# A change to a kernel

A Trainium2 kernel in Tile. Each change is traced through the code before it is run; then its result is given, and at the end why.

## The inputs

The reference program's inputs, by name, type and shape:

~~~text
x: float32 [512, 512]
src: int32 [16896]
dst: int32 [16896]
edge_type_2: int32 [16896]
L0_gnn_Wq: float32 [512, 512]
L0_gnn_bq: float32 [512]
L0_gnn_Wk: float32 [512, 512]
L0_gnn_bk: float32 [512]
L0_gnn_Wv: float32 [512, 512]
L0_gnn_bv: float32 [512]
L0_gnn_Wo: float32 [512, 512]
L0_gnn_bo: float32 [512]
L0_gnn_W1: float32 [512, 1024]
L0_gnn_b1: float32 [1024]
L0_gnn_W2: float32 [1024, 512]
L0_gnn_b2: float32 [512]
L0_gnn_g1: float32 [512]
L0_gnn_be1: float32 [512]
L0_gnn_g2: float32 [512]
L0_gnn_be2: float32 [512]
L1_gnn_lin_W: float32 [512, 512]
L1_gnn_lin_b: float32 [512]
L1_gnn_lin_a: float32 [512]
L1_gnn_conv_W1: float32 [2, 512, 512]
L1_gnn_conv_b1: float32 [2, 512]
L1_gnn_conv_a: float32 [2]
L1_gnn_conv_W2: float32 [2, 512, 512]
L1_gnn_conv_b2: float32 [2, 512]
L1_gnn_bn_gamma: float32 [2, 512]
L1_gnn_bn_beta: float32 [2, 512]
L2_gnn_W: float32 [512, 512]
L2_gnn_b: float32 [512]
L3_gnn_basis1: float32 [30, 512, 512]
L3_gnn_att1: float32 [2, 30]
L3_gnn_gate_w1: float32 [2, 512, 1]
L3_gnn_root1: float32 [512, 512]
L3_gnn_bias1: float32 [512]
L3_gnn_basis2: float32 [30, 512, 512]
L3_gnn_att2: float32 [2, 30]
L3_gnn_gate_w2: float32 [2, 512, 1]
L3_gnn_root2: float32 [512, 512]
L3_gnn_bias2: float32 [512]
~~~

## The kernel

This version passes the check below.

~~~python
from contextlib import ExitStack
import concourse.bass as bass
import concourse.tile as tile
from concourse import mybir
from concourse.masks import make_identity
from concourse._compat import with_exitstack
F32 = mybir.dt.float32
F16 = mybir.dt.float16
I32 = mybir.dt.int32
F32R = mybir.dt.float32r
AF = mybir.ActivationFunctionType
ALU = mybir.AluOpType
AX = mybir.AxisListType
P = 128
N = 512
D = 512
T = N // P
E = 16896
NCH = E // P
H = 8
HD = D // H
NB = 30
KB = NB * T
RB = 4
G = 16
FEW = 4095
LESS = 2.0 ** -12
MARGIN = 2
SIGNED = (14, 27, 27, 27)
AHEAD = 4
EPS = 1e-5
SLOPE = 0.01
HALF = 1984 * LESS
ROUND = 1.5 * 2.0 ** 23
BQ, BK, B1, CB1, CB2, GAM, BET, GW1, GW2, NCOL = 0, 4, 8, 16, 24, 32, 40, 48, 56, 64
CA, AT1, AT2, NSC = 0, 2, 62, 122
ROWS = ["bv", "bo", "g1", "be1", "b2", "g2", "be2", "lin_b", "lin_a", "l2_b", "bias1", "bias2"]
class Stream:
    def __init__(self, loads, ahead):
        self.loads, self.tiles, self.at, self.ahead = loads, [], 0, ahead
        self.start(ahead)
    def start(self, upto):
        while len(self.tiles) < min(upto, len(self.loads)):
            self.tiles.append(self.loads[len(self.tiles)]())
    def take(self):
        self.at += 1
        self.start(self.at + self.ahead - 1)
        return self.tiles[self.at - 1]
@with_exitstack
def gnn_kernel(ctx: ExitStack, tc: tile.TileContext, out: bass.AP, a: dict):
    nc = tc.nc
    const = ctx.enter_context(tc.tile_pool(name="const", bufs=1))
    small = ctx.enter_context(tc.tile_pool(name="small", bufs=2))
    work = ctx.enter_context(tc.tile_pool(name="work", bufs=1))
    wpool = ctx.enter_context(tc.tile_pool(name="w", bufs=3))
    rpool = ctx.enter_context(tc.tile_pool(name="rows", bufs=5))
    spool = ctx.enter_context(tc.tile_pool(name="sums", bufs=2))
    bpool = ctx.enter_context(tc.tile_pool(name="basis", bufs=AHEAD))
    pbas = ctx.enter_context(tc.tile_pool(name="pbas", bufs=1, space=bass.MemoryType.PSUM))
    edges = ExitStack()
    psum = [edges.enter_context(tc.tile_pool(name="psum", bufs=1, space=bass.MemoryType.PSUM))]
    turn = [["ao", "ao", "ps"], 0]
    def bank(tag):
        return psum[-1].tile([P, 512], F32, tag=tag, name=tag, bufs={"cnt": 2, "ao": 2, "ps": 1, "acc": 4, "pr": 2, "pg": 1}[tag])
    def ps():
        turn[1] += 1
        return bank(turn[0][turn[1] % len(turn[0])])
    def big(tag):
        return work.tile([P, T, 512], F32, tag=tag, name="big" + tag)
    def nat(ap):
        return ap.rearrange("(k p) f -> p k f", p=P)
    ep = edges.enter_context(tc.tile_pool(name="edges", bufs=1))
    op = edges.enter_context(tc.tile_pool(name="onehot", bufs=6))
    raw = ExitStack()
    rp = raw.enter_context(tc.tile_pool(name="raw", bufs=1))
    idx = rp.tile([P, 3, P], I32, name="idx")
    idx2 = rp.tile([NCH - P, 3, P], I32, name="idx2")
    for i, name in enumerate(("dst", "src", "edge_type_2")):
        nc.sync.dma_start(idx[:, i, :], a[name][0:P * P].rearrange("(c p) -> c p", p=P))
        nc.sync.dma_start(idx2[:, i, :], a[name][P * P:E].rearrange("(c p) -> c p", p=P))
    x = const.tile([P, T, D], F32, name="x")
    nc.scalar.dma_start(x, nat(a["x"]))
    cols = const.tile([P, NCOL], F32, name="cols")
    nc.gpsimd.dma_start(cols, a["cols"])
    scal = const.tile([P, NSC], F32, name="scal")
    nc.gpsimd.dma_start(scal, a["scal"].to_broadcast([P, NSC]))
    ident = const.tile([P, P], F32, name="ident")
    make_identity(nc, ident)
    it = rp.tile([P, N], I32, name="it")
    nc.gpsimd.iota(it, pattern=[[1, N]], base=0, channel_multiplier=0)
    Bc = [const.tile([P, T, N], F32, name=f"Bc{r}") for r in range(2)]
    zero = ep.tile([P, 512], F16, name="zero")
    nc.gpsimd.memset(zero, 0.0)
    def w_load(ap, queue=nc.gpsimd):
        def load():
            t = wpool.tile([P, T, 512], F32, tag="w", name="w")
            queue.dma_start(t, nat(ap))
            return t
        return load
    weights = Stream(
        [w_load(a[n], nc.sync) for n in ("Wq", "Wk", "Wv")] + [w_load(a["Wo"])]
        + [w_load(a["W1"][:, 512 * i:512 * i + 512]) for i in range(2)]
        + [w_load(a["W2"][512 * i:512 * i + 512, :]) for i in range(2)]
        + [w_load(a["lin_WT"])]
        + [w_load(a[n][l]) for l in range(2) for n in ("conv_W1T", "conv_W2T")]
        + [w_load(a[n]) for n in ("l2_W", "root1", "root2")],
        2,
    )
    def row_load(i):
        def load():
            t = rpool.tile([P, 512], F32, tag="row", name="row")
            nc.gpsimd.dma_start(t, a["rows"][i:i + 1, :].to_broadcast([P, 512]))
            return t
        return load
    rows = Stream([row_load(i) for i in range(len(ROWS))], 4)
    def basis_load(l, n, g):
        def load():
            t = bpool.tile([KB, RB, 512], F32, tag="basis", name="basis")
            of = a[f"basis{l + 1}"].rearrange("b (q n j g) o -> (b q) n j g o", q=T, j=4, g=RB)
            nc.sync.dma_start(t, of[:, n, :, g, :])
            return t
        return load
    bases = Stream([basis_load(l, n, g) for l in range(2) for n in range(P // G) for g in range(RB)], 0)
    bases.ahead = AHEAD
    dram = ctx.enter_context(tc.tile_pool(name="dram", bufs=1, space=bass.MemoryType.DRAM))
    summed = [dram.tile([P // G, P, 512], F32, name=f"summed{l}") for l in range(2)]
    wide = [const.tile([P, 64], F32, name=f"wide{l}") for l in range(2)]
    sums = []
    def basis_step(n=1):
        for _ in range(n):
            if bases.at == 2 * P // RB:
                return
            l, at = divmod(bases.at, P // RB)
            t = bases.take()
            n, g = divmod(at, RB)
            if g == 0:
                sums[:] = [pbas.tile([P, 512], F32, tag="bas", name="bas")]
            for j in range(4):
                tc.keep_in_program_order(nc.tensor.matmul(
                    sums[0][32 * j:32 * j + 32, :], lhsT=wide[l][:KB, 24 - 8 * g:56 - 8 * g],
                    rhs=t[:, j, :], start=(g == 0), stop=(g == RB - 1)))
            if g == RB - 1:
                o = spool.tile([P, 512], F32, tag="sums", name="sums")
                nc.scalar.copy(o, sums[0])
                nc.scalar.dma_start(summed[l][n], o)
    def wrel_load(l, r):
        def load():
            t = late.tile([P, T, 512], F32, tag="wrel", name="wrel", bufs=2)
            of = summed[l].rearrange("n (x m) o -> (n x) m o", m=2 * T)
            nc.gpsimd.dma_start(t, of[:, T * r:T * r + T, :])
            return t
        return load
    eps = const.tile([P, 1], F32, name="eps")
    nc.vector.memset(eps, EPS)
    ones = const.tile([P, 1], F32, name="ones")
    nc.vector.memset(ones, 1.0)
    def select():
        vi = rp.tile([P, NB], I32, name="vi")
        nc.gpsimd.iota(vi, pattern=[[-T, NB]], base=0, channel_multiplier=1)
        qi = rp.tile([P, T], I32, name="qi")
        nc.gpsimd.iota(qi, pattern=[[1, T]], base=0, channel_multiplier=0)
        v = rp.tile([P, NB], F32, name="v")
        nc.vector.tensor_copy(v, vi)
        q4 = rp.tile([P, T], F32, name="q4")
        nc.vector.tensor_copy(q4, qi)
        low = rp.tile([P, NB], F32, name="low")
        nc.vector.tensor_scalar(low, v, 0.0, None, op0=ALU.is_ge)
        sel = rp.tile([P, NB], F32, name="sel")
        nc.vector.scalar_tensor_tensor(sel, v, float(T - 1), low, op0=ALU.is_le, op1=ALU.mult)
        pick = rp.tile([P, 5, NB], F32, name="pick")
        nc.vector.tensor_mul(pick[:, 0, :], v, sel)
        att = scal[:, AT1:AT1 + 4 * NB].rearrange("p (x b) -> p x b", b=NB)
        nc.vector.tensor_mul(pick[:, 1:5, :], att, sel[:, None, :].to_broadcast([P, 4, NB]))
        got = rp.tile([P, 5], F32, name="got")
        nc.vector.tensor_reduce(got, pick, AX.X, ALU.add)
        isq = rp.tile([P, T], F32, name="isq")
        nc.vector.tensor_scalar(isq, q4, got[:, 0:1], None, op0=ALU.is_equal)
        for l in range(2):
            nc.gpsimd.memset(wide[l], 0.0)
            for r in range(2):
                at = 1 + 2 * l + r
                nc.vector.tensor_scalar(wide[l][:, 24 + T * r:24 + T * r + T], isq, got[:, at:at + 1], None,
                                        op0=ALU.mult)
    def product(p, pairs):
        for i, (lhsT, rhs) in enumerate(pairs):
            nc.tensor.matmul(p, lhsT=lhsT, rhs=rhs, start=(i == 0), stop=(i == len(pairs) - 1))
    def ts(i):
        return slice(i * P, (i + 1) * P)
    def flip(src, s, dst=None):
        p = ps()
        for k in range(T):
            nc.tensor.transpose(p[:, ts(k)], src[:, s, ts(k)], ident)
        p = p.rearrange("q (k n) -> q k n", k=T)
        if dst is None:
            return p
        nc.scalar.copy(dst[:, :, ts(s)], p)
    def stat(name, n=1):
        return small.tile([P, n], F32, name=name, bufs=3)
    def stats(v):
        st = stat("st", 6)
        nc.vector.bn_stats(st, v)
        mv = stat("mv", 2)
        nc.vector.bn_aggr(mv, st)
        sd = stat("sd")
        nc.scalar.activation(sd, mv[:, 1:2], AF.Sqrt, bias=eps)
        rstd = stat("rstd")
        nc.vector.reciprocal(rstd, sd)
        return mv[:, 0:1], rstd
    def norm_relu(to, v):
        mean, rstd = stats(v)
        nm = stat("nm")
        nc.vector.tensor_scalar(nm, mean, rstd, -1.0, op0=ALU.mult, op1=ALU.mult)
        nc.scalar.activation(to, v, AF.Relu, bias=nm, scale=rstd)
    def norm_affine(v, g, b):
        mean, rstd = stats(v)
        nc.vector.scalar_tensor_tensor(v, v, mean, g, op0=ALU.subtract, op1=ALU.mult)
        nc.vector.scalar_tensor_tensor(v, v, rstd, b, op0=ALU.mult, op1=ALU.add)
    Cl = const.tile([P, T, N], F32, name="Cl")
    mask = const.tile([P, T, N], F16, name="mask")
    deg = const.tile([P, T], F32, name="deg")
    share = NCH // T
    span = [(max(0, share * t - MARGIN), min(NCH, share * t + share + MARGIN)) for t in range(T)]
    tiles_of = [[t for t in range(T) if span[t][0] <= c < span[t][1]] for c in range(NCH)]
    iot = ep.tile([P, N], F16, name="iot")
    nc.vector.tensor_copy(iot, it)
    key = ep.tile([P, 4, NCH], F32, name="key")
    p = ps()
    pk = p[:, :3 * NCH].rearrange("p (i c) -> p i c", i=3)
    for ix, c0 in ((idx, 0), (idx2, P)):
        n = ix.shape[0]
        kn = rp.tile([n, 3, P], F32, name=f"kn{c0}")
        nc.vector.tensor_copy(kn, ix)
        for i in range(3):
            nc.tensor.transpose(pk[:, i, c0:c0 + n], kn[:, i, :], ident[:n, :n])
    nc.vector.tensor_copy(key[:, 0:2, :], pk[:, 0:2, :])
    nc.vector.tensor_scalar(key[:, 2, :], pk[:, 2, :], 0.0, LESS, op0=ALU.is_equal, op1=ALU.max)
    nc.vector.tensor_scalar(key[:, 3, :], key[:, 1, :], -1.0, 0.5, op0=ALU.mult, op1=ALU.add)
    made = {}
    made["h"], made["hT"] = big("A"), big("B")
    for t in range(T):
        norm_relu(made["h"][:, t, :], x[:, t, :])
    for t in range(T):
        flip(made["h"], t, made["hT"])
    lim = rp.tile([P, 2, NCH], F32, name="lim")
    for c0 in range(NCH):
        if c0 and tiles_of[c0] == tiles_of[c0 - 1]:
            continue
        c1 = next((c for c in range(c0, NCH) if tiles_of[c] != tiles_of[c0]), NCH)
        nc.gpsimd.memset(lim[:, 0, c0:c1], float(P * tiles_of[c0][0]))
        nc.gpsimd.memset(lim[:, 1, c0:c1], float(P * tiles_of[c0][-1] + P))
    stray = ep.tile([P, NCH], F32, name="stray")
    flag = const.tile([1, 1], I32, name="flag")
    few = const.tile([1, 1], I32, name="few")
    def look_for_strays():
        over = rp.tile([P, NCH], F32, name="over")
        nc.vector.tensor_tensor(stray, key[:, 0, :], lim[:, 0, :], ALU.is_lt)
        nc.vector.tensor_tensor(over, key[:, 0, :], lim[:, 1, :], ALU.is_ge)
        nc.vector.tensor_add(stray, stray, over)
        some = rp.tile([P, 1], F32, name="some")
        nc.vector.tensor_reduce(some, stray, AX.X, ALU.max)
        p = ps()
        nc.tensor.matmul(p[0:1, 0:1], lhsT=some, rhs=ones, start=True, stop=True)
        nc.vector.tensor_copy(flag, p[0:1, 0:1])
    nc.gpsimd.memset(mask, 0.0)
    strayed = dram.tile([2, P, T * N], F32, name="strayed")
    def count_strays():
        far = ep.tile([P, 3, NCH], F32, name="far")
        for r in range(2):
            nc.vector.scalar_tensor_tensor(far[:, r, :], key[:, 0, :], 1.0, stray, op0=ALU.add, op1=ALU.mult)
            kind = small.tile([P, N], F32, name="u")
            nc.vector.tensor_scalar(kind[:, :NCH], key[:, 2, :], 1.0, None, op0=(ALU.is_equal, ALU.not_equal)[r])
            nc.vector.tensor_mul(far[:, r, :], far[:, r, :], kind[:, :NCH])
            nc.vector.memset(Bc[r], 0.0)
        nc.vector.tensor_scalar(far[:, 2, :], key[:, 1, :], 1.0, None, op0=ALU.add)
        nc.vector.tensor_scalar(far, far, -1.0, None, op0=ALU.add)
        with tc.For_i(0, NCH, 1):
            hs = op.tile([P, N], F16, name="hs")
            nc.vector.tensor_scalar(hs, iot, far[:, 2, 0:1], None, op0=ALU.is_equal)
            for t in range(T):
                for r in range(2):
                    hd = op.tile([P, 2 * P], F16, name="hd")
                    nc.vector.tensor_scalar(hd[:, :P], iot[:, ts(t)], far[:, r, 0:1], None, op0=ALU.is_equal)
                    p = bank("ps")
                    nc.tensor.matmul(p, lhsT=hd[:, :P], rhs=hs, start=True, stop=True)
                    nc.vector.tensor_add(Bc[r][:, t, :], Bc[r][:, t, :], p)
            step = small.tile([P, N], F32, name="u")[:, :3 * (NCH - 1)].rearrange("p (i c) -> p i c", i=3)
            nc.vector.tensor_copy(step, far[:, :, 1:])
            nc.vector.tensor_copy(far[:, :, :NCH - 1], step)
        for t in range(T):
            some = small.tile([P, N], F32, name="u")
            nc.vector.tensor_add(some, Bc[0][:, t, :], Bc[1][:, t, :])
            nc.vector.tensor_scalar(mask[:, t, :], some, 0.0, None, op0=ALU.is_gt)
        for r in range(2):
            nc.gpsimd.dma_start(strayed[r], Bc[r].rearrange("p t n -> p (t n)"))
    def project_T(at, tag, name):
        w = weights.take()
        o = made[name] = big(tag)
        for m in range(T):
            p = ps()
            product(p, [(w[:, k, ts(m)], made["hT"][:, k, :]) for k in range(T)])
            nc.scalar.activation(o[:, m, :], p, AF.Identity, bias=cols[:, at + m:at + m + 1])
            yield
    def project_v():
        w = weights.take()
        v = made["v"] = big("E")
        bv = rows.take()
        for t in range(T):
            p = ps()
            product(p, [(made["hT"][:, k, ts(t)], w[:, k, :]) for k in range(T)])
            nc.vector.tensor_add(v[:, t, :], p, bv)
            yield
    signed = [{c0 + i for i in range(c1 - c0) if (i + 1) * SIGNED[t] // (c1 - c0) > i * SIGNED[t] // (c1 - c0)}
              for t, (c0, c1) in enumerate(span)]
    bank_of = {}
    for t in range(T):
        for c in range(*span[t]):
            bank_of.setdefault(c, 0 if c in signed[t] else 1)
    in_bank = [[[c for c in range(*span[t]) if bank_of[c] == b] for b in range(2)] for t in range(T)]
    assert all(len(cs) <= 31 for pair in in_bank for cs in pair)
    kept = {}
    def chunk(c, t, cnt):
        b = bank_of[c]
        if c in kept:
            hd, hs, first = kept.pop(c)
        else:
            first = tiles_of[c][0]
            both = len(tiles_of[c]) == 2
            w = P * len(tiles_of[c])
            hd = op.tile([P, 2 * P], F16, name="hd", tag="hd2" if both else "hd", bufs=4 if both else 6)
            nc.vector.tensor_scalar(hd[:, :w], iot[:, P * first:P * first + w], key[:, 0, c:c + 1],
                                    key[:, 2, c:c + 1], op0=ALU.is_equal, op1=ALU.mult)
            hs = op.tile([P, N], F16, name="hs", tag="hs2" if both else "hs", bufs=4 if both else 6)
            if b == 0:
                nc.scalar.activation(hs, iot, AF.Sign, bias=key[:, 3, c:c + 1])
            else:
                nc.vector.tensor_scalar(hs, iot, key[:, 1, c:c + 1], None, op0=ALU.is_equal)
            if both:
                kept[c] = hd, hs, first
        nc.tensor.matmul(cnt[b], lhsT=hd[:, ts(t - first)], rhs=hs,
                         start=(c == in_bank[t][b][0]), stop=(c == in_bank[t][b][-1]))
    def counted(t, cnt):
        left = ep.tile([P, N + 1], F32, name="left")
        nc.scalar.copy(left[:, 1:], cnt[0])
        nc.scalar.activation(left[:, 0:1], cnt[0][:, N - 1:N], AF.Copy, scale=-1.0)
        nc.scalar.copy(Bc[1][:, t, :], cnt[1])
        nc.vector.tensor_sub(Bc[0][:, t, :], cnt[0], left[:, :N])
        nc.vector.scalar_tensor_tensor(mask[:, t, :], cnt[1], 0.0, mask[:, t, :], op0=ALU.is_gt, op1=ALU.max)
        nc.vector.scalar_tensor_tensor(mask[:, t, :], Bc[0][:, t, :], 0.0, mask[:, t, :], op0=ALU.is_gt, op1=ALU.max)
    def typed(t, rest):
        for b in range(2):
            v, u = Bc[b][:, t, :], rest[b][:, t, :]
            tc.keep_in_program_order(
                nc.vector.tensor_scalar(u, v, (0.5, 1.0)[b], -HALF, op0=ALU.mult, op1=ALU.add))
            nc.vector.tensor_scalar(v, u, ROUND, -ROUND, op0=ALU.add, op1=ALU.add)
            nc.vector.tensor_sub(u, u, v)
        nc.vector.tensor_add(rest[0][:, t, :], rest[0][:, t, :], rest[1][:, t, :])
        nc.vector.tensor_add(Bc[0][:, t, :], Bc[0][:, t, :], Bc[1][:, t, :])
        nc.vector.tensor_scalar(Bc[1][:, t, :], rest[0][:, t, :], 1 / LESS, 2 * HALF / LESS, op0=ALU.mult, op1=ALU.add)
    def transposed(t):
        total = small.tile([P, N], F32, name="u")
        nc.vector.tensor_add(total, Bc[0][:, t, :], Bc[1][:, t, :])
        loops = small.tile([P, N], F32, name="z")
        nc.scalar.activation(loops, total, AF.Copy, accum_out=deg[:, t:t + 1])
        p = ps()
        for s in range(T):
            nc.tensor.transpose(p[:, ts(s)], total[:, ts(s)], ident)
        nc.scalar.copy(Cl[:, :, ts(t)], p.rearrange("p (s n) -> p s n", s=T))
        nc.vector.tensor_add(Cl[:, t, ts(t)], Cl[:, t, ts(t)], ident)
    NH = N // 2
    ao = {}
    pool = []
    def heads():
        for q in range(2):
            for b in range(2):
                for i in range(2):
                    yield 4 * q + 2 * b + i, 2 * q + i, b
    def tree(sc, to, op_):
        half = pool[0].tile([P, H // 2, NH], F32, name="half", bufs=1)
        nc.vector.tensor_tensor(half, sc[:, 0:4, :], sc[:, 4:8, :], op_)
        nc.vector.tensor_tensor(half[:, 0:2, :], half[:, 0:2, :], half[:, 2:4, :], op_)
        nc.vector.tensor_tensor(to, half[:, 0, :], half[:, 1, :], op_)
    def attention(part, mt):
        ns = slice(part * NH, (part + 1) * NH)
        qT, kT = made["q"], made["k"]
        sc = pool[0].tile([P, H, NH], F32, name="sc")
        for q in range(2):
            p = psum[0].tile([P, 2, 2, NH], F32, tag="sc", name="psc", bufs=1)
            for i in range(2):
                for b in range(2):
                    bs = slice(HD * b, HD * b + HD)
                    nc.tensor.matmul(p[:, b, i, :], lhsT=kT[bs, 2 * q + i, ts(mt)], rhs=qT[bs, 2 * q + i, ns],
                                     start=True, stop=True)
            nc.vector.scalar_tensor_tensor(
                sc[:, 4 * q:4 * q + 4, :], p.rearrange("p b i n -> p (b i) n"), HD ** -0.5,
                mask[:, mt, None, ns].to_broadcast([P, 4, NH]), op0=ALU.mult, op1=ALU.mult)
            yield
        mx = pool[0].tile([P, NH], F32, name="mx")
        tree(sc, mx, ALU.max)
        yield
        nc.vector.tensor_sub(sc, sc, mx[:, None, :].to_broadcast([P, H, NH]))
        nc.scalar.activation(sc, sc, AF.Exp)
        yield
        rec = pool[0].tile([P, NH], F32, name="rec")
        tree(sc, rec, ALU.add)
        nc.vector.reciprocal(rec, rec)
        yield
        nc.vector.tensor_mul(sc, sc, rec[:, None, :].to_broadcast([P, H, NH]))
        yield
        if mt == 0:
            ao[part] = [bank(("ao", "cnt")[part]) for _ in range(2)]
            for j in range(2):
                nc.tensor.matmul(ao[part][j], lhsT=zero[:, :P], rhs=zero, start=True, stop=False)
        for s, hp, b in heads():
            nc.tensor.matmul(
                ao[part][hp // 2][HD * b:HD * b + HD, hp % 2 * NH:hp % 2 * NH + NH],
                lhsT=made["v"][:, mt, (2 * hp + b) * HD:(2 * hp + b + 1) * HD], rhs=sc[:, s, :],
                start=False, stop=False)
        if mt == T - 1:
            for j in range(2):
                nc.tensor.matmul(ao[part][j], lhsT=zero[:, :P], rhs=zero, start=False, stop=True)
                nc.scalar.copy(aoT[:, 2 * j:2 * j + 2, ns], ao[part][j].rearrange("p (i n) -> p i n", i=2))
        yield
    def chain(*gens):
        for g in gens:
            yield from g
    def advance(gen, n=1):
        for _ in range(n):
            next(gen, None)
    proj = chain(project_T(BQ, "C", "q"), project_T(BK, "D", "k"))
    proj_v = project_v()
    for t in range(T):
        cnt = [bank("cnt") for _ in range(2)]
        side = attention(0, t - 1) if t else None
        n = 0
        if t == 1:
            advance(proj_v)
            advance(side)
        for c in range(*span[t]):
            chunk(c, t, cnt)
            n += 1
            if t == 0 and n == 4:
                look_for_strays()
                bases.start(AHEAD)
            if t == 0 and n == 12:
                select()
                raw.close()
                pool.append(edges.enter_context(tc.tile_pool(name="attn", bufs=2)))
            if t == 0 and n % 4 == 0:
                advance(proj)
            if t == 1 and n % 8 == 0:
                advance(proj_v)
            if t and n % 5 == 3:
                advance(side)
            if n % 7 == 3 and (t or n > 20):
                basis_step()
        if t == 0:
            strays = nc.values_load(flag[0:1, 0:1])
            with tc.If(strays > 0):
                count_strays()
        if t:
            for _ in side:
                pass
        counted(t, cnt)
        if t == 0:
            for _ in proj:
                pass
        if t == 1:
            for _ in proj_v:
                pass
            aoT = big("B")
    last = None
    for part, mt in ((0, 3), (1, 0), (1, 1), (1, 2), (1, 3)):
        g = attention(part, mt)
        advance(g, 2)
        if last:
            advance(last, 2)
            basis_step(mt % 2)
            advance(last, 2)
            basis_step(2)
            for _ in last:
                pass
        else:
            basis_step(2)
        advance(g, 1)
        last = g
    basis_step(2)
    for _ in last:
        pass
    edges.close()
    psum.append(ctx.enter_context(tc.tile_pool(name="psum2", bufs=1, space=bass.MemoryType.PSUM)))
    turn[0] = ["pr", "pr", "pg"]
    late = ctx.enter_context(tc.tile_pool(name="late", bufs=1))
    h = made["h"]
    def rounded(counts, tag):
        r = late.tile([P, T, N], F32R, tag=tag, name=tag)
        for t in range(T):
            nc.gpsimd.tensor_copy(r[:, t, :], counts[:, t, :])
        return counts, r
    def parts(hi, lo):
        return [late.tile([P, T, 512], F32R, tag=t, name=t) if t in "FG" else
                work.tile([P, T, 512], F32R, tag=t, name="big" + t) for t in (hi, lo)]
    def f32(v):
        return v.bitcast(F32)
    def exactly(emit):
        with tc.If(made["few"] > 0) as branch:
            emit(lambda v: v, 1)
        with branch.Else():
            emit(f32, 0)
    def settle(l, h2T, m, xn):
        if l == 0:
            p = flip(h2T, m)
            nc.scalar.copy(xn[0][:, :, ts(m)], p)
            nc.vector.tensor_sub(xn[1][:, :, ts(m)], p, f32(xn[0][:, :, ts(m)]))
        else:
            nc.vector.tensor_add(x[:, :, ts(m)], x[:, :, ts(m)], flip(h2T, m))
    w = weights.take()
    bo, g1, be1 = (rows.take() for _ in range(3))
    h1, h1T = big("C"), big("D")
    for t in range(T):
        p = ps()
        product(p, [(aoT[:, k, ts(t)], w[:, k, :]) for k in range(T)])
        v = h1[:, t, :]
        nc.vector.tensor_add(v, p, bo)
        nc.vector.tensor_add(v, v, h[:, t, :])
        norm_affine(v, g1, be1)
        if t:
            flip(h1, t - 1, h1T)
    basis_step(3)
    rest = [late.tile([P, T, N], F32, tag="wrel", name="rest", bufs=2) for _ in range(2)]
    for t in range(T):
        typed(t, rest)
    strays = nc.values_load(flag[0:1, 0:1], engines=[mybir.EngineType.Pool])
    with tc.If(strays > 0):
        for r in range(2):
            for t in range(T):
                some = late.tile([P, N], F32, name="some")
                nc.gpsimd.dma_start(some, strayed[r, :, t * N:(t + 1) * N])
                nc.gpsimd.tensor_add(Bc[r][:, t, :], Bc[r][:, t, :], some)
    w = [weights.take(), weights.take()]
    ff = [big("E"), big("B")]
    for half in range(2):
        ns = slice(half * NH, (half + 1) * NH)
        for i in range(2):
            for m in range(T):
                p = ps()
                product(p[:, :NH], [(w[i][:, k, ts(m)], h1T[:, k, ns]) for k in range(T)])
                at = B1 + T * i + m
                nc.scalar.activation(ff[i][:, m, ns], p[:, :NH], AF.Relu, bias=cols[:, at:at + 1])
                if half == 0 and i == 0 and m == 2:
                    flip(h1, T - 1, h1T)
            basis_step(2)
    w = [weights.take(), weights.take()]
    b2, g2, be2 = (rows.take() for _ in range(3))
    y, hT = big("A"), big("D")
    for t in range(T):
        p = ps()
        product(p, [(ff[i][:, k, ts(t)], w[i][:, k, :]) for i in range(2) for k in range(T)])
        v = y[:, t, :]
        nc.vector.tensor_add(v, p, b2)
        nc.vector.tensor_add(v, v, h1[:, t, :])
        norm_affine(v, g2, be2)
        nc.vector.tensor_add(x[:, t, :], x[:, t, :], v)
        norm_relu(v, x[:, t, :])
        if t > 1:
            flip(y, t - 2, hT)
        transposed(t)
        if t:
            basis_step(1)
    high = small.tile([P, T], F32, name="high", bufs=1)
    nc.vector.tensor_scalar(high, deg, float(FEW - 1), None, op0=ALU.is_gt)
    p = ps()
    nc.tensor.matmul(p[0:1, 0:T], lhsT=ones, rhs=high, start=True, stop=True)
    sum4 = small.tile([P, 1], F32, name="sum4", bufs=1)
    nc.vector.tensor_reduce(sum4[0:1, :], p[0:1, 0:T], AX.X, ALU.add)
    nc.vector.tensor_scalar(few, sum4[0:1, :], 0.0, None, op0=ALU.is_equal)
    sd = stat("sd4", T)
    nc.scalar.activation(sd, deg, AF.Sqrt, bias=ones)
    dinv = const.tile([P, T], F32, name="dinv")
    nc.vector.reciprocal(dinv, sd)
    made["few"] = nc.values_load(few[0:1, 0:1], engines=[mybir.EngineType.PE])
    Clx = rounded(Cl, "R0")
    w = weights.take()
    lin_b, lin_a = rows.take(), rows.take()
    xn = parts("C", "F")
    acc = [bank("acc") for _ in range(T)]
    def gather(ks):
        def emit(f, c):
            for k in ks:
                for m in range(T):
                    for i in range(2):
                        nc.tensor.matmul(acc[m], lhsT=f(xn[i][:, k, ts(m)]), rhs=Clx[c][:, k, :],
                                         start=(k == 0 and i == 0), stop=(k == T - 1 and i == 1))
        exactly(emit)
    for t in range(T):
        if t == 3:
            flip(y, 3, hT)
            gather((0,))
        p = ps()
        product(p, [(hT[:, k, ts(t)], w[:, k, :]) for k in range(T)])
        if t == 0:
            flip(y, 2, hT)
        z = small.tile([P, 512], F32, name="z")
        nc.vector.tensor_add(z, p, lin_b)
        u = small.tile([P, 512], F32, name="u")
        nc.vector.scalar_tensor_tensor(u, z, 0.0, lin_a, op0=ALU.min, op1=ALU.mult)
        nc.vector.scalar_tensor_tensor(u, z, 0.0, u, op0=ALU.max, op1=ALU.add)
        nc.scalar.copy(xn[0][:, t, :], u)
        nc.vector.tensor_sub(xn[1][:, t, :], u, f32(xn[0][:, t, :]))
    gather((1, 2, 3))
    for l in range(2):
        aT = big("E")
        if l:
            acc = [bank("acc") for _ in range(T)]
            def emit(f, c):
                for m in range(T):
                    product(acc[m], [(f(xn[i][:, k, ts(m)]), Clx[c][:, k, :]) for k in range(T) for i in range(2)])
            exactly(emit)
        for m in range(T):
            p = acc[m]
            if m % 2:
                nc.vector.tensor_copy(aT[:, m, :], p)
            else:
                nc.scalar.copy(aT[:, m, :], p)
        w = weights.take()
        h1T = big("B")
        for m in range(T):
            p = ps()
            product(p, [(w[:, k, ts(m)], aT[:, k, :]) for k in range(T)])
            at = CB1 + T * l + m
            z = small.tile([P, 512], F32, name="z")
            nc.scalar.activation(z, p, AF.Identity, bias=cols[:, at:at + 1])
            u = small.tile([P, 512], F32, name="u")
            nc.vector.tensor_scalar(u, z, 0.0, scal[:, CA + l:CA + l + 1], op0=ALU.min, op1=ALU.mult)
            nc.vector.scalar_tensor_tensor(h1T[:, m, :], z, 0.0, u, op0=ALU.max, op1=ALU.add)
        basis_step(2)
        w = weights.take()
        h2T = big("D")
        if l == 0:
            xn = parts("A", "G")
        for m in range(T):
            p = ps()
            product(p, [(w[:, k, ts(m)], h1T[:, k, :]) for k in range(T)])
            at = CB2 + T * l + m
            v = h2T[:, m, :]
            nc.scalar.activation(v, p, AF.Identity, bias=cols[:, at:at + 1])
            mean, rstd = stats(v)
            at = T * l + m
            sg = stat("sg")
            nc.vector.tensor_mul(sg, rstd, cols[:, GAM + at:GAM + at + 1])
            off = stat("off")
            nc.vector.tensor_mul(off, mean, sg)
            nc.vector.tensor_sub(off, cols[:, BET + at:BET + at + 1], off)
            nc.scalar.activation(v, v, AF.Relu, bias=off, scale=sg)
            if m > 1:
                settle(l, h2T, m - 2, xn)
        if l == 0:
            settle(l, h2T, 2, xn)
            basis_step(2)
            settle(l, h2T, 3, xn)
        else:
            basis_step(2)
            settle(l, h2T, 2, xn)
            basis_step(3)
            settle(l, h2T, 3, xn)
            basis_step(4)
    h, hT = big("A"), big("B")
    w = weights.take()
    hs = parts("C", "F")
    for t in range(T):
        norm_relu(h[:, t, :], x[:, t, :])
    for t in range(T):
        flip(h, t, hT)
        p = ps()
        product(p, [(hT[:, k, ts(t)], w[:, k, :]) for k in range(T)])
        nc.scalar.activation(hs[0][:, t, :], p, AF.Copy, scale=dinv[:, t:t + 1])
        nc.vector.scalar_tensor_tensor(hs[1][:, t, :], p, dinv[:, t:t + 1], f32(hs[0][:, t, :]),
                                       op0=ALU.mult, op1=ALU.subtract)
    l2_b, bias = rows.take(), rows.take()
    h = big("D")
    for t in range(T):
        p = ps()
        def emit(f, c):
            product(p, [(Clx[c][:, k, ts(t)], f(hs[i][:, k, :])) for k in range(T) for i in range(2)])
        exactly(emit)
        z = small.tile([P, 512], F32, name="z")
        nc.vector.scalar_tensor_tensor(z, p, dinv[:, t:t + 1], l2_b, op0=ALU.mult, op1=ALU.add)
        u = small.tile([P, 512], F32, name="u")
        nc.vector.scalar_tensor_tensor(u, z, SLOPE, z, op0=ALU.mult, op1=ALU.max)
        nc.vector.tensor_add(x[:, t, :], x[:, t, :], u)
        norm_relu(h[:, t, :], x[:, t, :])
    class Layer:
        def __init__(self, l, h, hT):
            self.h, self.hT, self.root = h, hT, weights.take()
            self.gw = cols[:, (GW1, GW2)[l]:(GW1, GW2)[l] + 8]
            self.gates = bank("pg")
            self.out = []
        def look(self, t):
            flip(self.h, t, self.hT)
            product(self.gates[:, 2 * t:2 * t + 2],
                    [(self.hT[:, k, ts(t)], self.gw[:, 2 * k:2 * k + 2]) for k in range(T)])
        def begin(self, t):
            self.out.append(bank("acc"))
            for k in range(T):
                nc.tensor.matmul(self.out[t], lhsT=self.hT[:, k, ts(t)], rhs=self.root[:, k, :],
                                 start=(k == 0), stop=False)
        def messages(self, tg, tu):
            gate = small.tile([P, T, 2], F32, name="gate")
            nc.scalar.activation(gate.rearrange("p t r -> p (t r)"), self.gates[:, :2 * T], AF.Sigmoid)
            g = [parts(*tags) for tags in tg]
            for r in range(2):
                for t in range(T):
                    v, by = self.h[:, t, :], gate[:, t, r:r + 1]
                    nc.scalar.activation(g[r][0][:, t, :], v, AF.Copy, scale=by)
                    nc.vector.scalar_tensor_tensor(g[r][1][:, t, :], v, by, f32(g[r][0][:, t, :]),
                                                   op0=ALU.mult, op1=ALU.subtract)
            self.uT = []
            turn[0] = ["pr", "pr", "pg"]
            for r in range(2):
                o = big(tu[r])
                for m in range(T):
                    p = ps()
                    def emit(f, c):
                        product(p, [(f(g[r][i][:, k, ts(m)]), Bcx[r][c][:, k, :])
                                    for k in range(T) for i in range(2)])
                    exactly(emit)
                    if m % 2:
                        nc.vector.tensor_copy(o[:, m, :], p)
                    else:
                        nc.scalar.copy(o[:, m, :], p)
                self.uT.append(o)
            turn[0] = ["pr"]
        def end(self, t, wrel):
            for r in range(2):
                for k in range(T):
                    nc.tensor.matmul(self.out[t], lhsT=self.uT[r][:, k, ts(t)], rhs=wrel[r][:, k, :],
                                     start=False, stop=(r == 1 and k == T - 1))
            return self.out[t]
    Bcx = [rounded(Bc[0], "R0"), rounded(Bc[1], "R1")]
    turn[0] = ["pr"]
    first = Layer(0, h, big("E"))
    first.look(0)
    first.look(1)
    first.begin(0)
    first.look(2)
    basis_step(1)
    first.look(3)
    for t in range(1, T):
        first.begin(t)
    first.messages(("AB", "GF"), "CD")
    basis_step(2 * P // RB)
    bias2 = rows.take()
    for t in range(T):
        nc.vector.tensor_add(x[:, t, :], x[:, t, :], bias2)
    wrel = [wrel_load(0, r)() for r in range(2)]
    second = Layer(1, big("A"), big("B"))
    for t in range(T):
        p = first.end(t, wrel)
        v = second.h[:, t, :]
        nc.vector.tensor_add(v, p, bias)
        nc.scalar.activation(v, v, AF.Relu)
        if t:
            second.look(t - 1)
        if t > 1:
            second.begin(t - 2)
    second.look(3)
    for t in (2, 3):
        second.begin(t)
    wrel = [wrel_load(1, r)() for r in range(2)]
    second.messages(("EF", "GD"), "CE")
    for t in range(T):
        p = second.end(t, wrel)
        o = small.tile([P, 512], F32, name="u")
        nc.vector.tensor_add(o, p, x[:, t, :])
        nc.sync.dma_start(out[ts(t), :], o)
_WHOLE = {"Wq": "L0_gnn_Wq", "Wk": "L0_gnn_Wk", "Wv": "L0_gnn_Wv", "Wo": "L0_gnn_Wo", "W1": "L0_gnn_W1",
          "W2": "L0_gnn_W2", "l2_W": "L2_gnn_W", "basis1": "L3_gnn_basis1", "basis2": "L3_gnn_basis2",
          "root1": "L3_gnn_root1", "root2": "L3_gnn_root2", "x": "x", "src": "src", "dst": "dst",
          "edge_type_2": "edge_type_2"}
_ROWS = {"bv": "L0_gnn_bv", "bo": "L0_gnn_bo", "g1": "L0_gnn_g1", "be1": "L0_gnn_be1", "b2": "L0_gnn_b2",
         "g2": "L0_gnn_g2", "be2": "L0_gnn_be2", "lin_b": "L1_gnn_lin_b", "lin_a": "L1_gnn_lin_a",
         "l2_b": "L2_gnn_b", "bias1": "L3_gnn_bias1", "bias2": "L3_gnn_bias2"}
_COLS = ["L0_gnn_bq", "L0_gnn_bk", "L0_gnn_b1", "L1_gnn_conv_b1", "L1_gnn_conv_b2", "L1_gnn_bn_gamma",
         "L1_gnn_bn_beta"]
def kernel(**inputs):
    import numpy as np
    import concourse.bacc as bacc
    from concourse.bass_utils import run_bass_kernel_spmd
    i = {k: np.asarray(v) for k, v in inputs.items()}
    laid = {k: i[v] for k, v in _WHOLE.items()}
    laid["lin_WT"] = i["L1_gnn_lin_W"].T
    laid["conv_W1T"] = i["L1_gnn_conv_W1"].transpose(0, 2, 1)
    laid["conv_W2T"] = i["L1_gnn_conv_W2"].transpose(0, 2, 1)
    laid["rows"] = np.stack([i[_ROWS[n]] for n in ROWS])
    over_p = [i[n].reshape(-1, P).T for n in _COLS]
    over_p += [i[f"L3_gnn_gate_w{l}"].reshape(2, T, P).transpose(2, 1, 0).reshape(P, 2 * T) for l in (1, 2)]
    laid["cols"] = np.concatenate(over_p, axis=1)
    laid["scal"] = np.concatenate(
        [i[n].reshape(-1) for n in ("L1_gnn_conv_a", "L3_gnn_att1", "L3_gnn_att2")])[None, :]
    nc = bacc.Bacc("TRN2", target_bir_lowering=False, num_devices=1)
    arrays, args = {}, {}
    for name, v in laid.items():
        v = np.ascontiguousarray(v)
        arrays[f"in_{name}"] = v
        args[name] = nc.dram_tensor(f"in_{name}", v.shape, mybir.dt.from_np(v.dtype), kind="ExternalInput").ap()
    res = nc.dram_tensor("res", (N, D), F32, kind="ExternalOutput").ap()
    with tile.TileContext(nc) as tc:
        gnn_kernel(tc, res, args)
    r = run_bass_kernel_spmd(nc, [arrays], core_ids=[0])
    return r.results[0]["res"]
~~~

## The check

Each version is built for the chip and then run in the instruction-level simulator with its race detector on. The run must end, and the outputs must be finite and agree with the reference within bounds. A version can fail by a data race, a semaphore race, a deadlock, NaN or inf, wrong values, a read of memory that it has not written, or a refusal by the build. The simulator fills memory that was never written with NaN and refuses most reads of bytes that still belong to an earlier tile. Tile gives a tile its slot at its first write; tiles of one tag take their slots in the order in which the code first writes them, while other ready work may be reordered; a deadlock over slots is found when the kernel is built.

## Change 1, to the kernel above

~~~diff
--- before.py
+++ after.py
@@ -6,6 +6,7 @@
 from concourse._compat import with_exitstack
 F32 = mybir.dt.float32
 F16 = mybir.dt.float16
+BF16 = mybir.dt.bfloat16
 I32 = mybir.dt.int32
 F32R = mybir.dt.float32r
 AF = mybir.ActivationFunctionType
@@ -26,10 +27,11 @@
 FEW = 4095
 LESS = 2.0 ** -12
 MARGIN = 2
-SIGNED = (14, 27, 27, 27)
+SIGNED = (14, 24, 24, 24)
 AHEAD = 4
 EPS = 1e-5
 SLOPE = 0.01
+FAR = -1e30
 HALF = 1984 * LESS
 ROUND = 1.5 * 2.0 ** 23
 BQ, BK, B1, CB1, CB2, GAM, BET, GW1, GW2, NCOL = 0, 4, 8, 16, 24, 32, 40, 48, 56, 64
@@ -79,7 +81,8 @@
         nc.sync.dma_start(idx[:, i, :], a[name][0:P * P].rearrange("(c p) -> c p", p=P))
         nc.sync.dma_start(idx2[:, i, :], a[name][P * P:E].rearrange("(c p) -> c p", p=P))
     x = const.tile([P, T, D], F32, name="x")
-    nc.scalar.dma_start(x, nat(a["x"]))
+    for t in range(T):
+        nc.scalar.dma_start(x[:, t, :], a["x"][t * P:(t + 1) * P, :])
     cols = const.tile([P, NCOL], F32, name="cols")
     nc.gpsimd.dma_start(cols, a["cols"])
     scal = const.tile([P, NSC], F32, name="scal")
@@ -215,8 +218,9 @@
         mean, rstd = stats(v)
         nc.vector.scalar_tensor_tensor(v, v, mean, g, op0=ALU.subtract, op1=ALU.mult)
         nc.vector.scalar_tensor_tensor(v, v, rstd, b, op0=ALU.mult, op1=ALU.add)
-    Cl = const.tile([P, T, N], F32, name="Cl")
-    mask = const.tile([P, T, N], F16, name="mask")
+    apart = const.tile([P, T, N], BF16, name="apart")
+    far_off = const.tile([P, P], BF16, name="far_off")
+    nc.vector.tensor_scalar(far_off, ident, FAR, None, op0=ALU.mult)
     deg = const.tile([P, T], F32, name="deg")
     share = NCH // T
     span = [(max(0, share * t - MARGIN), min(NCH, share * t + share + MARGIN)) for t in range(T)]
@@ -261,7 +265,7 @@
         p = ps()
         nc.tensor.matmul(p[0:1, 0:1], lhsT=some, rhs=ones, start=True, stop=True)
         nc.vector.tensor_copy(flag, p[0:1, 0:1])
-    nc.gpsimd.memset(mask, 0.0)
+    nc.gpsimd.memset(apart, 1.0)
     strayed = dram.tile([2, P, T * N], F32, name="strayed")
     def count_strays():
         far = ep.tile([P, 3, NCH], F32, name="far")
@@ -289,7 +293,7 @@
         for t in range(T):
             some = small.tile([P, N], F32, name="u")
             nc.vector.tensor_add(some, Bc[0][:, t, :], Bc[1][:, t, :])
-            nc.vector.tensor_scalar(mask[:, t, :], some, 0.0, None, op0=ALU.is_gt)
+            nc.vector.tensor_scalar(apart[:, t, :], some, 0.0, None, op0=ALU.is_equal)
         for r in range(2):
             nc.gpsimd.dma_start(strayed[r], Bc[r].rearrange("p t n -> p (t n)"))
     def project_T(at, tag, name):
@@ -344,8 +348,8 @@
         nc.scalar.activation(left[:, 0:1], cnt[0][:, N - 1:N], AF.Copy, scale=-1.0)
         nc.scalar.copy(Bc[1][:, t, :], cnt[1])
         nc.vector.tensor_sub(Bc[0][:, t, :], cnt[0], left[:, :N])
-        nc.vector.scalar_tensor_tensor(mask[:, t, :], cnt[1], 0.0, mask[:, t, :], op0=ALU.is_gt, op1=ALU.max)
-        nc.vector.scalar_tensor_tensor(mask[:, t, :], Bc[0][:, t, :], 0.0, mask[:, t, :], op0=ALU.is_gt, op1=ALU.max)
+        for held in (cnt[1], Bc[0][:, t, :]):
+            nc.vector.scalar_tensor_tensor(apart[:, t, :], held, 0.0, apart[:, t, :], op0=ALU.is_equal, op1=ALU.mult)
     def typed(t, rest):
         for b in range(2):
             v, u = Bc[b][:, t, :], rest[b][:, t, :]
@@ -374,35 +378,34 @@
             for b in range(2):
                 for i in range(2):
                     yield 4 * q + 2 * b + i, 2 * q + i, b
-    def tree(sc, to, op_):
-        half = pool[0].tile([P, H // 2, NH], F32, name="half", bufs=1)
-        nc.vector.tensor_tensor(half, sc[:, 0:4, :], sc[:, 4:8, :], op_)
-        nc.vector.tensor_tensor(half[:, 0:2, :], half[:, 0:2, :], half[:, 2:4, :], op_)
-        nc.vector.tensor_tensor(to, half[:, 0, :], half[:, 1, :], op_)
     def attention(part, mt):
         ns = slice(part * NH, (part + 1) * NH)
         qT, kT = made["q"], made["k"]
         sc = pool[0].tile([P, H, NH], F32, name="sc")
         for q in range(2):
             p = psum[0].tile([P, 2, 2, NH], F32, tag="sc", name="psc", bufs=1)
+            for b in range(2):
+                nc.tensor.matmul(p[:, b], lhsT=far_off, rhs=apart[:, mt, None, ns].to_broadcast([P, 2, NH]),
+                                 start=True, stop=False)
             for i in range(2):
                 for b in range(2):
                     bs = slice(HD * b, HD * b + HD)
                     nc.tensor.matmul(p[:, b, i, :], lhsT=kT[bs, 2 * q + i, ts(mt)], rhs=qT[bs, 2 * q + i, ns],
-                                     start=True, stop=True)
-            nc.vector.scalar_tensor_tensor(
-                sc[:, 4 * q:4 * q + 4, :], p.rearrange("p b i n -> p (b i) n"), HD ** -0.5,
-                mask[:, mt, None, ns].to_broadcast([P, 4, NH]), op0=ALU.mult, op1=ALU.mult)
+                                     start=False, stop=(i == 1))
+            nc.scalar.copy(sc[:, 4 * q:4 * q + 4, :], p.rearrange("p b i n -> p (b i) n"))
             yield
-        mx = pool[0].tile([P, NH], F32, name="mx")
-        tree(sc, mx, ALU.max)
+        half = pool[0].tile([P, H // 2, NH], F32, name="half", bufs=1)
+        nc.vector.tensor_max(half, sc[:, 0:4, :], sc[:, 4:8, :])
+        nc.vector.tensor_max(half[:, 0:2, :], half[:, 0:2, :], half[:, 2:4, :])
+        nc.vector.tensor_max(half[:, 0, :], half[:, 0, :], half[:, 1, :])
         yield
-        nc.vector.tensor_sub(sc, sc, mx[:, None, :].to_broadcast([P, H, NH]))
-        nc.scalar.activation(sc, sc, AF.Exp)
+        nc.vector.tensor_sub(sc, sc, half[:, 0:1, :].to_broadcast([P, H, NH]))
+        nc.scalar.activation(sc, sc, AF.Exp, scale=HD ** -0.5)
         yield
-        rec = pool[0].tile([P, NH], F32, name="rec")
-        tree(sc, rec, ALU.add)
-        nc.vector.reciprocal(rec, rec)
+        p = bank("ps")[:, :NH]
+        product(p, [(ident, sc[:, j, :]) for j in range(H)])
+        rec = pool[0].tile([P, NH], F32, name="rec", bufs=2)
+        nc.vector.reciprocal(rec, p)
         yield
         nc.vector.tensor_mul(sc, sc, rec[:, None, :].to_broadcast([P, H, NH]))
         yield
@@ -441,10 +444,13 @@
             if t == 0 and n == 4:
                 look_for_strays()
                 bases.start(AHEAD)
+                strays = nc.values_load(flag[0:1, 0:1])
+                with tc.If(strays > 0):
+                    count_strays()
             if t == 0 and n == 12:
                 select()
                 raw.close()
-                pool.append(edges.enter_context(tc.tile_pool(name="attn", bufs=2)))
+                pool.append(edges.enter_context(tc.tile_pool(name="attn", bufs=3)))
             if t == 0 and n % 4 == 0:
                 advance(proj)
             if t == 1 and n % 8 == 0:
@@ -453,10 +459,6 @@
                 advance(side)
             if n % 7 == 3 and (t or n > 20):
                 basis_step()
-        if t == 0:
-            strays = nc.values_load(flag[0:1, 0:1])
-            with tc.If(strays > 0):
-                count_strays()
         if t:
             for _ in side:
                 pass
@@ -468,28 +470,24 @@
             for _ in proj_v:
                 pass
             aoT = big("B")
-    last = None
-    for part, mt in ((0, 3), (1, 0), (1, 1), (1, 2), (1, 3)):
-        g = attention(part, mt)
-        advance(g, 2)
-        if last:
-            advance(last, 2)
-            basis_step(mt % 2)
-            advance(last, 2)
-            basis_step(2)
-            for _ in last:
+    under = []
+    for block in ((0, 3), (1, 0), (1, 1), (1, 2), (1, 3), None, None):
+        if len(under) == 2 or not block:
+            for _ in under.pop(0):
                 pass
-        else:
-            basis_step(2)
-        advance(g, 1)
-        last = g
-    basis_step(2)
-    for _ in last:
-        pass
+            basis_step(1)
+        if under:
+            advance(under[-1], 2)
+            basis_step(1)
+        if block:
+            under.append(attention(*block))
+            advance(under[-1], 2)
+            basis_step(1)
     edges.close()
     psum.append(ctx.enter_context(tc.tile_pool(name="psum2", bufs=1, space=bass.MemoryType.PSUM)))
     turn[0] = ["pr", "pr", "pg"]
     late = ctx.enter_context(tc.tile_pool(name="late", bufs=1))
+    Cl = late.tile([P, T, N], F32, name="Cl")
     h = made["h"]
     def rounded(counts, tag):
         r = late.tile([P, T, N], F32R, tag=tag, name=tag)
~~~

### Trace

1. Hunks in order.
   - Constants: `BF16` and `FAR = -1e30` are new. `SIGNED` goes from 27 to 24 for t = 1..3, which moves chunks between the two `cnt` banks.
   - `x` is loaded by four scalar-queue DMAs.
   - `Cl` leaves `const`. `mask` (F16) becomes `apart` (BF16, inverted), and `far_off` [P,P] BF16 is new.
   - The memset becomes 1.0, and `count_strays` and `counted` update `apart`.
   - `attention`: bf16 matmuls seed both `psc` banks, the scores accumulate, and ScalarE copies out. `half` holds the maximum, a PE product in tag `ps` sums the heads, and the scale moves into Exp.
   - The stray `If` moves to t = 0, n = 4. `attn` bufs becomes 3.
   - The tail loop is rewritten with `under`. `Cl` becomes a `late` tile.

2. x load. `nat` puts row k*P+p at x[p,k,:]. The new DMA puts rows t*P..t*P+127 at x[:, t, :]. The four cover the same bytes once each.

3. SIGNED. Spans are (0,35), (31,68), (64,101), (97,132). Bank 0 of t=0 gets 14 chunks and bank 1 gets 21. For t=1, 24 of 37 are marked signed, and chunks 31..34 keep t=0's choice, so the split is about 24/13 with a shift of at most 4. The t=3 split is about 24/11. All are at most 31, so the `assert` holds, and 31*128 = 3968 = 2*1984 still fits `HALF`. `start` and `stop` come from `in_bank`, so they follow the new split.

4. Is `apart` the exact inverse of `mask`? It starts at 1; each held count multiplies it by (count == 0). Counts are sums of 1 and 2^-12, exact in fp32. For the signed bank, the difference of neighbouring columns is exactly 0 or twice a weight, and column 0 uses minus the last column. Neither `held` is negative, so == 0 is the complement of > 0. `count_strays` writes (some == 0), after the memset and before any `counted`. Each `scalar_tensor_tensor` has at most one PSUM input, `cnt[1]`.

5. Do masked pairs keep their meaning? The old code multiplied scores by 0, and softmax runs over the 8 heads, so a masked pair gave 1/8 per head. Now the seed is diag(-1e30) times `apart`: -1e30 where no edge exists, 0 elsewhere. The fp32 spacing near 1e30 is about 7e22, so the score vanishes and all eight heads hold the same value. Maximum minus itself is 0, exp is 1, and the result is 1/8. For unmasked pairs exp(scale*(s-max)) equals the old form, since scale is positive. Nothing reaches inf: -1e30 fits bf16 and fp32.

6. PSUM writes. `p` is [P,2,2,256] fp32, 4 KiB, and b selects one 2 KiB bank. The seed on `p[:, b]` writes 512 columns with `start=True`, setting every bit of that bank. Scores for i = 0, 1 then write 256 columns each with `start=False`, so they add. Is another group's bit cleared? No: each bank has one start, issued before its scores.

   Could different row tiles meet in one bank? Head rows 0-63 go only to bank 0 and rows 64-127 only to bank 1. The seed uses all 128 rows, so it shares row groups with either score matmul. MATMULs start and complete in program order, and the overlapping rows keep the seed and its score from being disjoint concurrent tiles.

   The i = 0 half never gets its own `stop`. The Trainium skill's PSUM page says `last_mm` behaves as 0x0 and that a synchronised read of a partial sum is allowed. The last matmul in each bank has `stop=True`. How the builder treats this is unseen, so a small doubt remains.

7. Operands. `far_off` and `apart` are both bf16; the moving side is [P,2,256] = 512 with a zero step. Mixing with fp32 scores in one fp32 accumulation is like the fp16 `zero` seed of `ao`. ScalarE may read PSUM. `half` is updated in place at identical addresses. `half[:, 0:1, :]` broadcasts to [P,8,256].

8. Head sum. `bank("ps")` has one buffer; eight identity products start at j=0 and stop at j=7, then `reciprocal` reads it. Can it wait on a held bank? `ps()` users could also want `ao`. At t=1 `proj_v` advances initially and at n=8, 16, 24, finishing its four tiles at 24. `side` advances initially and at 3, 8, 13, 18, 23, 28; its seventh step, which takes both `ao` banks, comes at n=28. The yield count is still 7, so no `ps()` asks for `ao` while it is held.

9. Stray block at n=4. It reads `stray`, `flag` and `key`, written by then. Chunks 0..3 hold four `hd`/`hs` slots of six, released by matmuls already emitted. `kept` is empty, since chunks below 31 belong to one tile. The `cnt` groups stay open, but the block's matmuls go to the `ps` bank, so their bits survive. `Bc` is dumped to `strayed` before `counted(0)` overwrites it, a dependency Tile tracks. `raw` is still open until n=12.

10. Tail by hand. Trip 1 starts (0,3). Trip 2 advances it through maximum and Exp, then starts (1,0). Trip 3 drains (0,3), advances (1,0), starts (1,1). Trip 4 drains (1,0), which takes `cnt` banks as `ao[1]` after `counted(3)` read them. The Nones drain (1,2), then (1,3). At most two `sc` are live of three slots; steps 3 and 4 of one block are adjacent, so `half` with one slot never blocks. Fewer basis steps here are recovered by `basis_step(2 * P // RB)`.

11. Space, padded to 32 bytes. Lasting pools: const 30912, small 9088, work 40960, w 24576, rows 10240, sums 4096, basis 32768, total 152640. Edge phase adds ep 8384, onehot 15360 and attn 24576+4096+2048 = 30720: 207104. Late phase adds Cl 8192, R0/R1 16384, F/G 16384, wrel 16384, some 2048 = 59392: 212032. The limit is about 212992. The late phase grew only by `far_off`'s 256 bytes, so it fits, with about 1 KiB left.

12. `Cl` in `late`: first written in `transposed`, after `edges.close()`. Each t fills columns ts(t) for all four s, so all of it is written before `rounded` reads it.

13. Weighing. No fault follows from the printed lines. The riskiest new access is the read of `psc` after mixed seed and scores; it is closed by one `start=True` per bank over all 512 columns and by the ordered copy-out. The tight late space and the unstopped half are residual doubts. The forecast is that the version will pass.

Verdict before the run: it passes the check (chance of passing: 77 in 100).

### Result

The version passed the check.

## Why change 1 passed

A near version read memory that it had not written, or went out of bounds:

~~~text
RuntimeError: Attempt to read data for sbuf tensor bigB_923 (id: 244) accessed memory that's potentially conflicting with
  - bigB_163 (line 71, id: 34)
~~~

From that version to this one:

~~~diff
--- before.py
+++ after.py
@@ -473,5 +473,5 @@
     under = []
     for block in ((0, 3), (1, 0), (1, 1), (1, 2), (1, 3), None, None):
-        if len(under) == 2:
+        if len(under) == 2 or not block:
             for _ in under.pop(0):
                 pass
~~~

The tail loop could most easily break at its end. `attention` has seven steps, and the seventh of (1,3) holds `nc.scalar.copy(aoT[:, 2 * j:2 * j + 2, ns], ...)`, the only write of `aoT`'s columns 256 to 511.

Block (1,3) gets two steps in trip 5 and two in trip 6. In trip 7 `under` holds one generator, so only `or not block` makes `under.pop(0)` run and drain it, emitting steps 5 to 7.

In the near version, `if len(under) == 2:` is false in trip 7. `advance(under[-1], 2)` then reaches step 6 of 7, and the last weighted sums and both copies are never emitted. The Wo product still reads `aoT[:, k, ts(t)]`, where t = 2 and 3 are the unwritten half.

The message names a read of `bigB_923` conflicting with `bigB_163`. These are likely `aoT = big("B")` and the earlier `made["hT"]`, also `big("B")`; tag B has one slot in `work`. The deciding rule, that most reads of bytes still belonging to an earlier tile are refused, comes from the check and the message; the step count comes from the code.

The trace in hindsight. The forecast was right. Step 10 decided it: "The Nones drain (1,2), then (1,3)" names two drains, and the second is exactly what the near version lacks, though step 13 ranked the `psc` read as riskier.

Step 10 is false in "Fewer basis steps here": the old tail calls 2+2+3+2+3+2 = 14, the new one 1+2+3+3+3+2+1 = 15.

Step 4 is false in "exactly 0 or twice a weight": repeated edges of one pair give twice the sum of their weights; the test against zero is unaffected.

The pass settles for the check the unstopped i = 0 half left open in step 6 and the space doubt; step 11's 212032 recounts correctly. Step 6's row-group argument rested on inference, and a simulator pass settles nothing about it on the chip.

To carry over. When a loop over generators is re-pipelined, count each generator's steps through the final drain trips, and check that the last one reaches the step that writes the tile read afterwards.
